# A change to a kernel

A Trainium2 kernel in Tile. Each change is traced through the code before it is run; then its result is given, and at the end why.

## The inputs

From the reference program:

~~~python
kernel_name = 'mk_gnn_ffn_d1_gnn_r8_61fc6c'
~~~

The reference program's inputs, by name, type and shape:

~~~text
x: float32 [384, 1024]
src: int32 [12288]
dst: int32 [12288]
edge_type_5: int32 [12288]
L0_gnn_edge_type_weights: float32 [4]
L0_gnn_wq: float32 [1024, 1024]
L0_gnn_bq: float32 [1024]
L0_gnn_wk: float32 [1024, 1024]
L0_gnn_bk: float32 [1024]
L0_gnn_wv: float32 [1024, 1024]
L0_gnn_bv: float32 [1024]
L0_gnn_wiq: float32 [1024, 1024]
L0_gnn_biq: float32 [1024]
L0_gnn_wik: float32 [1024, 1024]
L0_gnn_bik: float32 [1024]
L0_gnn_wiv: float32 [1024, 1024]
L0_gnn_biv: float32 [1024]
L0_gnn_wo: float32 [1024, 1024]
L0_gnn_bo: float32 [1024]
L0_ffn_w1_w: float32 [512, 1024]
L0_ffn_w1_s: float32 [512]
L0_ffn_w2_w: float32 [512, 1024]
L0_ffn_w2_s: float32 [512]
L0_ffn_h1_w: float32 [512, 512]
L0_ffn_h1_s: float32 [512]
L0_ffn_h2_w: float32 [512, 512]
L0_ffn_h2_s: float32 [512]
L0_ffn_w3_w: float32 [1024, 512]
L0_ffn_w3_s: float32 [1024]
~~~

## The kernel

This version passes the check below.

~~~python
from contextlib import ExitStack
import concourse.bass as bass
import concourse.tile as tile
from concourse import mybir
from concourse.masks import make_identity
from concourse._compat import with_exitstack
FP = mybir.dt.float32
BF = mybir.dt.bfloat16
HF = mybir.dt.float16
I32 = mybir.dt.int32
AF = mybir.ActivationFunctionType
ALU = mybir.AluOpType
N = 384
F = 1024
FH = 512
E = 12288
H = 16
D = 64
P = 128
NT = N // P
KF = F // P
KH = FH // P
NCOL = E // P
DEEP = 2
CHUNK = 8
CELLS = N * N
EPS = 1e-5
FAR = 1e30
BQ, BK, BV, BIQ, BIK, W1S, W2S, H1S, H2S = 0, 8, 16, 24, 32, 40, 44, 48, 52
NVEC = 56
@with_exitstack
def gnn_ffn_kernel(ctx: ExitStack, tc: tile.TileContext, x, edges, etw, vecs, rows,
                   wq, wiq, wk, wik, wv, wiv, wo, w1, w2, h1, h2, w3, out):
    nc = tc.nc
    const = ctx.enter_context(tc.tile_pool(name="const", bufs=1))
    wpool = ctx.enter_context(tc.tile_pool(name="weights", bufs=4))
    act = ctx.enter_context(tc.tile_pool(name="act", bufs=1))
    stage = ctx.enter_context(tc.tile_pool(name="stage", bufs=2))
    small = ctx.enter_context(tc.tile_pool(name="small", bufs=4))
    ps_mm = ctx.enter_context(tc.tile_pool(name="ps_mm", bufs=3, space=bass.MemoryType.PSUM))
    engines = mybir.EngineType
    order = ctx.enter_context(ExitStack())
    order.enter_context(tc.manual_schedule(
        engines={engines.SP, engines.Activation, engines.DVE, engines.PE}))
    wt = const.tile([P, 4], FP, name="wt")
    nc.scalar.dma_start(wt, bass.AP(tensor=etw.tensor, offset=etw.offset, ap=[[0, P], [1, 4]]))
    ed = const.tile([P, 3, NCOL], I32, name="ed")
    nc.scalar.dma_start(ed, edges)
    xs = act.tile([P, NT, F], FP, name="xs")
    for t in range(NT):
        nc.sync.dma_start(xs[:, t, :], x[t * P:(t + 1) * P, :])
    vec = const.tile([P, NVEC], FP, name="vec")
    nc.scalar.dma_start(vec, vecs)
    row = const.tile([P, 3, F], FP, name="row")
    def load_rows():
        nc.sync.dma_start(row, bass.AP(tensor=rows.tensor, offset=rows.offset,
                                       ap=[[0, P], [F, 3], [1, F]]))
    def load_w(name, parts):
        w = wpool.tile([P, 8 * FH], FP, tag="w", name=name)
        views, at = [], 0
        for src, c0, c1 in parts:
            k, n = src.shape[0] // P, c1 - c0
            v = w[:, at:at + k * n].rearrange("p (k n) -> p k n", k=k)
            tc.keep_in_program_order(
                nc.sync.dma_start(v, src[:, c0:c1].rearrange("(k p) n -> p k n", p=P)))
            views.append(v)
            at += k * n
        return views
    ident = const.tile([P, P], FP, name="ident")
    make_identity(nc, ident)
    eps = const.tile([P, 1], FP, name="eps")
    nc.vector.memset(eps, EPS)
    negw = const.tile([P, 4], FP, name="negw")
    biqs = const.tile([P, KF], FP, name="biqs")
    nmask = const.tile([P, NT, N], FP, name="nmask")
    def moments(t):
        st = small.tile([P, 2, 6], FP, name="st")
        for i in range(2):
            nc.vector.bn_stats(st[:, i, :], xs[:, t, i * FH:(i + 1) * FH])
        mv = small.tile([P, 2], FP, name="mv")
        nc.vector.bn_aggr(mv, st.rearrange("p a b -> p (a b)"))
        sd = small.tile([P, 1], FP, name="sd")
        nc.scalar.activation(sd, mv[:, 1:2], AF.Sqrt, bias=eps, scale=1.0)
        rs = small.tile([P, 1], FP, name="rs")
        nc.vector.reciprocal(rs, sd)
        mr = small.tile([P, 1], FP, name="mr")
        nc.vector.scalar_tensor_tensor(mr, mv[:, 0:1], -1.0, rs, op0=ALU.mult, op1=ALU.mult)
        return mv, rs, mr
    def layernorm_T(t):
        mv, rs, mr = moments(t)
        xn = stage.tile([P, F], FP, tag="stage", name="xn")
        nc.vector.tensor_scalar(xn[:, :FH], xs[:, t, :FH], mv[:, 0:1], rs,
                                op0=ALU.subtract, op1=ALU.mult)
        nc.scalar.activation(xn[:, FH:], xs[:, t, FH:], AF.Identity, bias=mr, scale=rs)
        return xn
    def transpose_in(xn, t, dst):
        for g in range(2):
            pt = ps_mm.tile([P, 4, P], FP, tag="mm", name="pt")
            for i in range(4):
                k = 4 * g + i
                nc.tensor.transpose(pt[:, i, :], xn[:, k * P:(k + 1) * P], ident)
            nc.scalar.copy(dst[:, 4 * g:4 * g + 4, t * P:(t + 1) * P], pt)
    def matmul_T(w, src, o):
        nk = w.shape[1]
        ps = ps_mm.tile([P, 512], FP, tag="mm", name="ps")
        for k in range(nk):
            nc.tensor.matmul(ps[:, :N], lhsT=w[:, k, o * P:(o + 1) * P], rhs=src[:, k, :],
                             start=(k == 0), stop=(k == nk - 1))
        return ps[:, :N]
    def matmul_R(w, src, t):
        nk = w.shape[1]
        ps = ps_mm.tile([P, 512], FP, tag="mm", name="ps")
        for k in range(nk):
            nc.tensor.matmul(ps[:, :w.shape[2]], lhsT=src[:, k, t * P:(t + 1) * P], rhs=w[:, k, :],
                             start=(k == 0), stop=(k == nk - 1))
        return ps[:, :w.shape[2]]
    halves = lambda name, w: [(f"{name}{i}", [(w, i * FH, (i + 1) * FH)]) for i in range(2)]
    plan = (halves("wq", wq) + halves("wiq", wiq) + halves("wv", wv) + halves("wiv", wiv)
            + halves("wk", wk) + halves("wik", wik) + halves("wo", wo)
            + [("w1", [(w1, 0, FH)]), ("w2", [(w2, 0, FH)]),
               ("h12", [(h1, 0, FH), (h2, 0, FH)]), ("w3", [(w3, 0, F)])])
    queue = []
    def prefetch():
        if plan:
            queue.append(load_w(*plan.pop(0)))
    prefetch()
    q2T = act.tile([P, KF, N], FP, name="q2T")
    k2T = act.tile([P, KF, N], FP, name="k2T")
    v2 = act.tile([P, NT, F], FP, name="v2")
    xT = act.tile([P, KF, N], FP, tag="xT", name="xT")
    with tc.tile_pool(name="edge", bufs=1) as ep, tc.tile_pool(name="krow", bufs=2) as krp, \
            tc.tile_pool(name="table", bufs=1, space=bass.MemoryType.DRAM) as dram:
        tab = dram.tile([CELLS + DEEP * P, 1], FP, name="tab")
        keyd = dram.tile([NCOL, P], FP, name="keyd")
        nc.gpsimd.memset(nmask, 0.0)
        for t in range(NT):
            nc.gpsimd.affine_select(nmask[:, t, :], nmask[:, t, :], pattern=[[1, N]], base=-t * P,
                                    channel_multiplier=-1, compare_op=ALU.not_equal, fill=1.0)
        jp = ep.tile([P, DEEP * P], I32, name="jp")
        nc.gpsimd.iota(jp, pattern=[[1, DEEP * P]], base=0, channel_multiplier=-1)
        spare = ep.tile([P, CHUNK], FP, name="spare")
        nc.gpsimd.iota(spare, pattern=[[0, CHUNK // DEEP], [P, DEEP]], base=CELLS,
                       channel_multiplier=1, allow_small_or_imprecise_dtypes=True)
        sp = ep.tile([P, 4, 4], FP, name="sp")
        nc.vector.scalar_tensor_tensor(sp[:, 0, :], wt, -1.0, wt, op0=ALU.mult, op1=ALU.max)
        nc.scalar.activation(sp[:, 1, :], sp[:, 0, :], AF.Exp, scale=-1.0)
        nc.scalar.activation(sp[:, 2, :], sp[:, 1, :], AF.Ln, bias=1.0, scale=1.0)
        later = ep.tile([P, DEEP * P], FP, name="later")
        nc.vector.tensor_scalar(later, jp, 0.0, None, op0=ALU.is_gt)
        bare = ep.tile([P, NT, N], FP, name="bare")
        nc.vector.tensor_scalar(bare, nmask, 0.0, FAR, op0=ALU.is_equal, op1=ALU.mult)
        edf = ep.tile([P, 2, NCOL], FP, name="edf")
        nc.vector.tensor_copy(edf, ed[:, 0:2, :])
        key = ep.tile([P, NCOL], FP, name="key")
        nc.vector.scalar_tensor_tensor(key, edf[:, 0, :], float(N), edf[:, 1, :],
                                       op0=ALU.mult, op1=ALU.add)
        kt = ps_mm.tile([P, 512], FP, tag="mm", name="kt")
        nc.tensor.transpose(kt[:NCOL, :P], key, ident)
        xn = [layernorm_T(0)]
        keyr = ep.tile([NCOL, P], FP, name="keyr")
        nc.vector.tensor_copy(keyr, kt[:NCOL, :P])
        nc.sync.dma_start(keyd, keyr)
        for t in range(NT):
            if t + 1 < NT:
                xn.append(layernorm_T(t + 1))
            transpose_in(xn[t], t, xT)
        nc.vector.scalar_tensor_tensor(sp[:, 3, :], wt, 0.0, sp[:, 2, :], op0=ALU.max, op1=ALU.add)
        nc.vector.tensor_scalar(negw, sp[:, 3, :], -1.0, None, op0=ALU.mult)
        nc.vector.scalar_tensor_tensor(bare, nmask, negw[:, 3:4], bare, op0=ALU.mult, op1=ALU.add)
        cells = tab[:CELLS, 0].rearrange("(t p m) -> p t m", t=NT, p=P)
        cnt = ep.tile([P, NCOL], FP, name="cnt")
        cell = ep.tile([P, NCOL], I32, name="cell")
        val = ep.tile([P, NCOL], FP, name="val")
        def values():
            ty = ep.tile([P, NCOL], I32, name="ty")
            nc.vector.tensor_scalar(ty, ed[:, 2, :], 3.0, None, op0=ALU.add)
            ty3 = ep.tile([P, NCOL], I32, name="ty3")
            nc.vector.tensor_single_scalar(ty3, ty, 3, op=ALU.bitwise_and)
            for j in range(4):
                vj = ep.tile([P, NCOL], FP, tag="vj", name="vj")
                nc.vector.tensor_scalar(vj if j else val, ty3, float(j), negw[:, j:j + 1],
                                        op0=ALU.is_equal, op1=ALU.mult)
                if j:
                    nc.vector.tensor_add(val, val, vj)
        def keys(c0):
            n = min(CHUNK + DEEP - 1, NCOL - c0)
            kr = krp.tile([P, CHUNK + DEEP - 1, P], FP, tag="kr", name="kr")
            src = keyd[c0:c0 + n, :]
            nc.sync.dma_start(kr[:, :n, :], bass.AP(tensor=src.tensor, offset=src.offset,
                                                    ap=[[0, P], [P, n], [1, P]]))
            return kr.rearrange("p c j -> p (c j)")
        def targets(c0, krf):
            for j in range(CHUNK):
                c = c0 + j
                w = min(DEEP, NCOL - c) * P
                jk = krp.tile([P, DEEP * P], BF, tag="jk", name="jk")
                nc.vector.scalar_tensor_tensor(jk[:, :w], krf[:, j * P:j * P + w], key[:, c:c + 1],
                                               later[:, :w], op0=ALU.is_equal, op1=ALU.mult,
                                               accum_out=cnt[:, c:c + 1])
            s = slice(c0, c0 + CHUNK)
            lost = krp.tile([P, CHUNK], FP, tag="lost", name="lost")
            nc.vector.scalar_tensor_tensor(lost, cnt[:, s], 0.0, spare, op0=ALU.is_gt, op1=ALU.mult)
            nc.vector.tensor_tensor(cell[:, s], key[:, s], lost, op=ALU.max)
        sent = []
        def after(ins, earlier):
            tc.add_manual_dep(ins, earlier.name, mybir.DependencyInfo(
                mybir.DependencyClass.Sync, mybir.DependencyReason.DATA), reason="table")
        def scatter(c0):
            for c in range(c0, c0 + CHUNK):
                i = nc.gpsimd.indirect_dma_start(
                    out=tab, in_=val[:, c:c + 1], in_offset=None,
                    out_offset=bass.IndirectOffsetOnAxis(ap=cell[:, c:c + 1], axis=0)).ins
                for other in sent[-DEEP + 1:]:
                    tc.declare_no_dep(i, other, reason="no cell in common")
                if len(sent) >= DEEP:
                    after(i, sent[-DEEP])
                sent.append(i)
        nc.vector.tensor_scalar(biqs, vec[:, BIQ:BIQ + KF], -0.125, None, op0=ALU.mult)
        for c0 in range(0, NCOL, CHUNK):
            kr = keys(c0)
            if c0 == 0:
                nc.sync.dma_start(cells, bare)
                prefetch()
            targets(c0, kr)
            if c0 == 0:
                values()
            scatter(c0)
            if c0 in (2 * CHUNK, 5 * CHUNK):
                prefetch()
        load_rows()
        read = nc.gpsimd.dma_start(nmask, cells).ins
        for i in sent[-DEEP:]:
            after(read, i)
        def project(src, name, bias, dst=None, scale=1.0):
            if dst is None:
                dst = act.tile([P, KF, N], FP, tag="t", name=name, bufs=2)
            for half in range(2):
                (w,) = queue.pop(0)
                for i in range(4):
                    o = 4 * half + i
                    ps = matmul_T(w, src, i)
                    nc.scalar.activation(dst[:, o, :], ps, AF.Identity, bias=bias[:, o:o + 1],
                                         scale=scale)
                prefetch()
            return dst
        qT = project(xT, "qT", vec[:, BQ:])
        project(qT, "q2T", biqs, dst=q2T, scale=-0.125)
        vT = project(xT, "vT", vec[:, BV:])
        for half in range(2):
            (w,) = queue.pop(0)
            c = slice(half * FH, (half + 1) * FH)
            for t in range(NT):
                ps = matmul_R(w, vT, t)
                nc.vector.tensor_add(v2[:, t, c], ps, row[:, 0, c])
            prefetch()
        for t in range(NT):
            tc.keep_in_program_order(
                nc.gpsimd.tensor_add(xs[:, t, :], xs[:, t, :], row[:, 1, :]))
        kT = project(xT, "kT", vec[:, BK:])
    wik = [queue.pop(0)[0] for _ in range(2)]
    aT = act.tile([P, KF, N], FP, tag="xT", name="aT")
    with tc.tile_pool(name="attn", bufs=1) as ap, \
            tc.tile_pool(name="ps_sc", bufs=2, space=bass.MemoryType.PSUM) as ps_sc, \
            tc.tile_pool(name="ps_pt", bufs=3, space=bass.MemoryType.PSUM) as ps_pt:
        pTs = [act.tile([P, KF, N], FP, tag="t", name="pTa", bufs=2),
               ap.tile([P, 2 * NT, N], FP, name="pTb")]
        es, dens = {}, {}
        def project_k2():
            for o in range(KF):
                ps = ps_mm.tile([P, 512], FP, tag="mm", name="ps")
                for k in range(KF):
                    nc.tensor.matmul(ps[:, :N], lhsT=wik[o // 4][:, k, o % 4 * P:(o % 4 + 1) * P],
                                     rhs=kT[:, k, :], start=(k == 0), stop=(k == KF - 1))
                    if k == KF - 1:
                        nc.scalar.activation(k2T[:, o, :], ps[:, :N], AF.Identity,
                                             bias=vec[:, BIK + o:BIK + o + 1])
                        if o % 4 == 3:
                            prefetch()
                    yield
        def scores(u):
            pair, t = divmod(u, NT)
            out = []
            for j in range(2):
                sc = ps_sc.tile([P, 512], FP, tag="sc", name="sc")
                r = slice(j * D, (j + 1) * D)
                nc.tensor.matmul(sc[:, :N], lhsT=q2T[r, pair, t * P:(t + 1) * P],
                                 rhs=k2T[r, pair, :], start=True, stop=True)
                out.append(sc)
            return out
        def exponentials(u, scs):
            t = u % NT
            es[u] = []
            dens[u] = small.tile([P, 2], FP, name="den")
            for j, sc in enumerate(scs):
                s = ap.tile([P, N], FP, tag="s", name="s", bufs=3)
                lo = small.tile([P, 1], FP, name="lo")
                nc.vector.tensor_tensor_reduce(s, sc[:, :N], nmask[:, t, :], 1.0, 3e38,
                                               op0=ALU.add, op1=ALU.min, accum_out=lo)
                e = ap.tile([P, N], FP, tag="e", name="e", bufs=6)
                nc.scalar.activation(e, s, AF.Exp, bias=lo, scale=-1.0,
                                     accum_out=dens[u][:, j:j + 1])
                es[u].append(e)
        def normalised(u):
            rd = small.tile([P, 2], FP, name="rd")
            nc.vector.reciprocal(rd, dens.pop(u))
            for j, e in enumerate(es[u]):
                nc.vector.tensor_scalar(e, e, rd[:, j:j + 1], None, op0=ALU.mult)
        def transposed(u):
            pair, t = divmod(u, NT)
            out = []
            for j, e in enumerate(es.pop(u)):
                pt = ps_pt.tile([P, NT, P], FP, tag="pt", name="pp")
                for m in range(NT):
                    nc.tensor.transpose(pt[:, m, :], e[:, m * P:(m + 1) * P], ident)
                out.append((pTs[pair % 2][:, j * NT:(j + 1) * NT, t * P:(t + 1) * P], pt))
            return out
        def weighted(pair):
            av = ps_mm.tile([P, 512], FP, tag="mm", name="av")
            for m in range(NT):
                for j in range(2):
                    h = 2 * pair + j
                    nc.tensor.matmul(av[j * D:(j + 1) * D, :N], lhsT=v2[:, m, h * D:(h + 1) * D],
                                     rhs=pTs[pair % 2][:, j * NT + m, :],
                                     start=(m == 0), stop=(m == NT - 1))
            nc.scalar.copy(aT[:, pair, :], av[:, :N])
        units = H // 2 * NT
        k2 = project_k2()
        done = 0
        for _ in range(2 * KF):
            next(k2)
        for u in range(units + 3):
            scs = scores(u) if u < units else None
            pt = transposed(u - 2) if 2 <= u < units + 2 else None
            if pt:
                nc.scalar.copy(*pt[0])
            if 1 <= u <= units:
                normalised(u - 1)
            if scs:
                exponentials(u, scs)
            if pt:
                nc.vector.tensor_copy(*pt[1])
            if u >= 3 and (u - 3) % NT == NT - 1:
                weighted((u - 3) // NT)
            share = min((u + 1) * 6 * KF // (units - 4), 6 * KF)
            for _ in range(share - done):
                next(k2)
            done = share
        for _ in k2:
            pass
    order.close()
    for half in range(2):
        (w,) = queue.pop(0)
        c = slice(half * FH, (half + 1) * FH)
        for t in range(NT):
            ps = matmul_R(w, aT, t)
            nc.vector.tensor_add(xs[:, t, c], ps, xs[:, t, c])
        prefetch()
    x2T = act.tile([P, KF, N], FP, tag="xT", name="x2T")
    for t in range(NT):
        transpose_in(layernorm_T(t), t, x2T)
    (w1s,), (w2s,) = queue.pop(0), queue.pop(0)
    g1 = act.tile([P, KF, N], FP, tag="t", name="g1", bufs=2)
    for o in range(KH):
        p1 = matmul_T(w1s, x2T, o)
        sl = stage.tile([P, N], FP, tag="sl", name="sl")
        nc.scalar.activation(sl, p1, AF.Silu, scale=vec[:, W1S + o:W1S + o + 1])
        p2 = matmul_T(w2s, x2T, o)
        nc.vector.scalar_tensor_tensor(g1[:, o, :], p2, vec[:, W2S + o:W2S + o + 1], sl,
                                       op0=ALU.mult, op1=ALU.mult)
    for w, s in zip(queue.pop(0), (H1S, H2S)):
        g2 = act.tile([P, KF, N], FP, tag="t", name="g2", bufs=2)
        for o in range(KH):
            ps = matmul_T(w, g1, o)
            nc.scalar.activation(g2[:, o, :], ps, AF.Gelu, scale=vec[:, s + o:s + o + 1])
        g1 = g2
    (w3s,) = queue.pop(0)
    parts = [(t, c, FH) for t in range(NT) for c in range(0, F, FH)]
    t, c, n = parts.pop()
    for t, c, n in parts + [(t, c, n // 2), (t, c + n // 2, n // 2)]:
        ps = matmul_R(w3s[:, :, c:c + n], g1, t)
        y = stage.tile([P, FH], FP, tag="stage", name="y")
        nc.vector.tensor_mul(y[:, :n], ps, row[:, 2, c:c + n])
        nc.vector.tensor_add(y[:, :n], y[:, :n], xs[:, t, c:c + n])
        nc.sync.dma_start(out[t * P:(t + 1) * P, c:c + n], y[:, :n])
def kernel(**inputs):
    import numpy as np
    import concourse.bacc as bacc
    from concourse.bass_utils import run_bass_kernel_spmd
    a = {k: np.asarray(v) for k, v in inputs.items()}
    g = lambda n: a["L0_gnn_" + n]
    f = lambda n: a["L0_ffn_" + n]
    T = lambda w: np.ascontiguousarray(w.T)
    col = lambda v: v.reshape(-1, P).T
    ins = {
        "x": np.ascontiguousarray(a["x"]),
        "edges": np.ascontiguousarray(np.stack(
            [a[n].reshape(NCOL, P).T for n in ("src", "dst", "edge_type_5")], axis=1)),
        "etw": np.ascontiguousarray(g("edge_type_weights")),
        "vecs": np.ascontiguousarray(np.concatenate(
            [col(g(n)) for n in ("bq", "bk", "bv", "biq", "bik")]
            + [col(f(n)) for n in ("w1_s", "w2_s", "h1_s", "h2_s")], axis=1)),
        "rows": np.ascontiguousarray(np.stack([g("biv"), g("bo"), f("w3_s")])),
        **{n: T(g(n)) for n in ("wq", "wiq", "wk", "wik", "wv", "wiv", "wo")},
        **{n: T(f(n + "_w")) for n in ("w1", "w2", "h1", "h2", "w3")},
    }
    nc = bacc.Bacc("TRN2", target_bir_lowering=False, num_devices=1)
    args = [nc.dram_tensor(f"in_{n}", v.shape, mybir.dt.from_np(v.dtype), kind="ExternalInput").ap()
            for n, v in ins.items()]
    out = nc.dram_tensor("out", (N, F), FP, kind="ExternalOutput").ap()
    with tile.TileContext(nc) as tc:
        gnn_ffn_kernel(tc, *args, out)
    r = run_bass_kernel_spmd(nc, [{f"in_{n}": v for n, v in ins.items()}], core_ids=[0])
    return r.results[0]["out"]
~~~

## The check

Each version is built for the chip and then run in the instruction-level simulator with its race detector on. The run must end, and the outputs must be finite and agree with the reference within bounds. A version can fail by a data race, a semaphore race, a deadlock, NaN or inf, wrong values, a read of memory that it has not written, or a refusal by the build. The simulator fills memory that was never written with NaN and refuses most reads of bytes that still belong to an earlier tile. Tile gives a tile its slot at its first write; tiles of one tag take their slots in the order in which the code first writes them, while other ready work may be reordered; a deadlock over slots is found when the kernel is built.

## Change 1, to the kernel above

~~~diff
--- before.py
+++ after.py
@@ -5,6 +5,7 @@
 from concourse.masks import make_identity
 from concourse._compat import with_exitstack
 FP = mybir.dt.float32
+FR = mybir.dt.float32r
 BF = mybir.dt.bfloat16
 HF = mybir.dt.float16
 I32 = mybir.dt.int32
@@ -55,14 +56,15 @@
     def load_rows():
         nc.sync.dma_start(row, bass.AP(tensor=rows.tensor, offset=rows.offset,
                                        ap=[[0, P], [F, 3], [1, F]]))
-    def load_w(name, parts):
-        w = wpool.tile([P, 8 * FH], FP, tag="w", name=name)
+    def load_w(name, parts, rounded=False):
+        w = wpool.tile([P, 8 * FH], FR if rounded else FP, tag="w", name=name)
         views, at = [], 0
         for src, c0, c1 in parts:
             k, n = src.shape[0] // P, c1 - c0
             v = w[:, at:at + k * n].rearrange("p (k n) -> p k n", k=k)
+            queue = nc.gpsimd if rounded else nc.sync
             tc.keep_in_program_order(
-                nc.sync.dma_start(v, src[:, c0:c1].rearrange("(k p) n -> p k n", p=P)))
+                queue.dma_start(v, src[:, c0:c1].rearrange("(k p) n -> p k n", p=P)))
             views.append(v)
             at += k * n
         return views
@@ -70,6 +72,8 @@
     make_identity(nc, ident)
     eps = const.tile([P, 1], FP, name="eps")
     nc.vector.memset(eps, EPS)
+    ones = const.tile([P, 1], FP, name="ones")
+    nc.vector.memset(ones, 1.0)
     negw = const.tile([P, 4], FP, name="negw")
     biqs = const.tile([P, KF], FP, name="biqs")
     nmask = const.tile([P, NT, N], FP, name="nmask")
@@ -116,9 +120,10 @@
         return ps[:, :w.shape[2]]
     halves = lambda name, w: [(f"{name}{i}", [(w, i * FH, (i + 1) * FH)]) for i in range(2)]
     plan = (halves("wq", wq) + halves("wiq", wiq) + halves("wv", wv) + halves("wiv", wiv)
-            + halves("wk", wk) + halves("wik", wik) + halves("wo", wo)
-            + [("w1", [(w1, 0, FH)]), ("w2", [(w2, 0, FH)]),
-               ("h12", [(h1, 0, FH), (h2, 0, FH)]), ("w3", [(w3, 0, F)])])
+            + halves("wk", wk) + halves("wik", wik) + halves("wo", wo))
+    ffn = [("w1", [(w1, 0, FH)]), ("w2", [(w2, 0, FH)]),
+           ("h12", [(h1, 0, FH), (h2, 0, FH)]), ("w3", [(w3, 0, F)])]
+    early = []
     queue = []
     def prefetch():
         if plan:
@@ -231,6 +236,19 @@
         read = nc.gpsimd.dma_start(nmask, cells).ins
         for i in sent[-DEEP:]:
             after(read, i)
+        bits = ep.tile([P, FH], I32, name="bits")
+        nc.vector.memset(bits, 0)
+        pieces = [(w, i) for w in (w1, w2, h1, h2, w3)
+                  for i in range(w.shape[0] * w.shape[1] // (P * F))]
+        def inspect(n):
+            for _ in range(min(n, len(pieces))):
+                w, i = pieces.pop(0)
+                raw = stage.tile([P, F], FP, tag="stage", name="raw")
+                nc.sync.dma_start(raw, bass.AP(tensor=w.tensor, offset=w.offset + i * P * F,
+                                               ap=[[F, P], [1, F]]))
+                for h in range(2):
+                    nc.vector.tensor_tensor(bits, bits, raw[:, h * FH:(h + 1) * FH].bitcast(I32),
+                                            op=ALU.bitwise_or)
         def project(src, name, bias, dst=None, scale=1.0):
             if dst is None:
                 dst = act.tile([P, KF, N], FP, tag="t", name=name, bufs=2)
@@ -244,8 +262,11 @@
                 prefetch()
             return dst
         qT = project(xT, "qT", vec[:, BQ:])
+        inspect(4)
         project(qT, "q2T", biqs, dst=q2T, scale=-0.125)
+        inspect(6)
         vT = project(xT, "vT", vec[:, BV:])
+        inspect(6)
         for half in range(2):
             (w,) = queue.pop(0)
             c = slice(half * FH, (half + 1) * FH)
@@ -257,6 +278,18 @@
             tc.keep_in_program_order(
                 nc.gpsimd.tensor_add(xs[:, t, :], xs[:, t, :], row[:, 1, :]))
         kT = project(xT, "kT", vec[:, BK:])
+        n = FH
+        while n > 1:
+            n //= 2
+            nc.vector.tensor_tensor(bits[:, :n], bits[:, :n], bits[:, n:2 * n], op=ALU.bitwise_or)
+        nc.vector.tensor_single_scalar(bits[:, 0:1], bits[:, 0:1], 0xFFF, op=ALU.bitwise_and)
+        bitf = ep.tile([P, 1], FP, name="bitf")
+        nc.vector.tensor_copy(bitf, bits[:, 0:1])
+        fl = ps_mm.tile([P, 512], FP, tag="mm", name="fl")
+        nc.tensor.matmul(fl[:1, :1], lhsT=bitf, rhs=ones, start=True, stop=True)
+        flag = const.tile([1, 1], I32, name="flag")
+        nc.vector.tensor_copy(flag, fl[:1, :1])
+        low_bits = nc.values_load(flag[0:1, 0:1], min_val=0, max_val=P * 0xFFF)
     wik = [queue.pop(0)[0] for _ in range(2)]
     aT = act.tile([P, KF, N], FP, tag="xT", name="aT")
     with tc.tile_pool(name="attn", bufs=1) as ap, \
@@ -275,7 +308,7 @@
                         nc.scalar.activation(k2T[:, o, :], ps[:, :N], AF.Identity,
                                              bias=vec[:, BIK + o:BIK + o + 1])
                         if o % 4 == 3:
-                            prefetch()
+                            early.append(load_w(*ffn[o // 4], rounded=True))
                     yield
         def scores(u):
             pair, t = divmod(u, NT)
@@ -347,41 +380,102 @@
             done = share
         for _ in k2:
             pass
+    wos = [queue.pop(0)[0] for _ in range(2)]
+    def rest(fast):
+        act_dt = FR if fast else FP
+        n_parts = 2 if fast else 1
+        def operand(kf, name, tag, **kw):
+            a = act.tile([P, n_parts * kf, N], act_dt, tag=tag, name=name, **kw)
+            return [a[:, i * kf:(i + 1) * kf, :] for i in range(n_parts)]
+        def operands(kf, name, tags):
+            return [act.tile([P, kf, N], act_dt, tag=tags[i], name=name) for i in range(n_parts)]
+        def remainder(lo, full, hi):
+            nc.vector.tensor_tensor(lo, full, hi.bitcast(FP), op=ALU.subtract)
+        def order_of(nk):
+            return ([(i, k) for i in range(n_parts) for k in range(nk - 1)]
+                    + [(i, nk - 1) for i in range(n_parts)])
+        def mm_T(w, src, o):
+            ps = ps_mm.tile([P, 512], FP, tag="mm", name="ps")
+            todo = order_of(w.shape[1])
+            for i, k in todo:
+                nc.tensor.matmul(ps[:, :N], lhsT=w[:, k, o * P:(o + 1) * P], rhs=src[i][:, k, :],
+                                 start=(i, k) == todo[0], stop=(i, k) == todo[-1])
+            return ps[:, :N]
+        def mm_R(w, src, t):
+            n = w.shape[2]
+            ps = ps_mm.tile([P, 512], FP, tag="mm", name="ps")
+            todo = order_of(w.shape[1])
+            for i, k in todo:
+                nc.tensor.matmul(ps[:, :n], lhsT=src[i][:, k, t * P:(t + 1) * P], rhs=w[:, k, :],
+                                 start=(i, k) == todo[0], stop=(i, k) == todo[-1])
+            return ps[:, :n]
+        def project_out(t):
+            for half in range(2):
+                c = slice(half * FH, (half + 1) * FH)
+                ps = matmul_R(wos[half], aT, t)
+                nc.vector.tensor_add(xs[:, t, c], ps, xs[:, t, c])
+        def transpose_x2(xn, t):
+            for g in range(2):
+                pt = ps_mm.tile([P, 4, P], FP, tag="mm", name="pt")
+                for i in range(4):
+                    k = 4 * g + i
+                    nc.tensor.transpose(pt[:, i, :], xn[:, k * P:(k + 1) * P], ident)
+                to = [x[:, 4 * g:4 * g + 4, t * P:(t + 1) * P] for x in x2T]
+                nc.scalar.copy(to[0], pt)
+                if fast:
+                    remainder(to[1], pt, to[0])
+        x2T = operands(KF, "x2T", ("q2T", "k2T"))
+        xn = []
+        for t in range(NT):
+            project_out(t)
+            xn.append(layernorm_T(t))
+            if t:
+                transpose_x2(xn[t - 1], t - 1)
+        if not fast:
+            plan.extend(ffn)
+            for _ in range(len(ffn)):
+                prefetch()
+        transpose_x2(xn[-1], NT - 1)
+        if fast:
+            (w1s,), (w2s,) = early
+            h12, (w3s,) = [load_w(*p, rounded=True) for p in ffn[2:]]
+        else:
+            (w1s,), (w2s,), h12, (w3s,) = [queue.pop(0) for _ in ffn]
+        g = operand(KH, "g1", "t", bufs=2)
+        for o in range(KH):
+            p1 = mm_T(w1s, x2T, o)
+            sl = stage.tile([P, N], FP, tag="sl", name="sl")
+            nc.scalar.activation(sl, p1, AF.Silu, scale=vec[:, W1S + o:W1S + o + 1])
+            p2 = mm_T(w2s, x2T, o)
+            full = stage.tile([P, N], FP, tag="gf", name="gf") if fast else g[0][:, o, :]
+            nc.vector.scalar_tensor_tensor(full, p2, vec[:, W2S + o:W2S + o + 1], sl,
+                                           op0=ALU.mult, op1=ALU.mult)
+            if fast:
+                nc.scalar.copy(g[0][:, o, :], full)
+                remainder(g[1][:, o, :], full, g[0][:, o, :])
+        for i, (w, s) in enumerate(zip(h12, (H1S, H2S))):
+            g2 = operand(KH, "g2", "t", bufs=2)
+            for o in range(KH):
+                ps = mm_T(w, g, o)
+                full = stage.tile([P, N], FP, tag="gf", name="gf") if fast else g2[0][:, o, :]
+                nc.scalar.activation(full, ps, AF.Gelu, scale=vec[:, s + o:s + o + 1])
+                if fast:
+                    nc.vector.tensor_copy(g2[0][:, o, :], full)
+                    remainder(g2[1][:, o, :], full, g2[0][:, o, :])
+            g = g2
+        parts = [(t, c, FH) for t in range(NT) for c in range(0, F, FH)]
+        t, c, n = parts.pop()
+        for t, c, n in parts + [(t, c, n // 2), (t, c + n // 2, n // 2)]:
+            ps = mm_R(w3s[:, :, c:c + n], g, t)
+            y = stage.tile([P, FH], FP, tag="stage", name="y")
+            nc.vector.tensor_mul(y[:, :n], ps, row[:, 2, c:c + n])
+            nc.vector.tensor_add(y[:, :n], y[:, :n], xs[:, t, c:c + n])
+            nc.sync.dma_start(out[t * P:(t + 1) * P, c:c + n], y[:, :n])
+    with tc.If(low_bits == 0, preferred_fallthrough_block=True) as exact:
+        rest(True)
+    with exact.Else():
+        rest(False)
     order.close()
-    for half in range(2):
-        (w,) = queue.pop(0)
-        c = slice(half * FH, (half + 1) * FH)
-        for t in range(NT):
-            ps = matmul_R(w, aT, t)
-            nc.vector.tensor_add(xs[:, t, c], ps, xs[:, t, c])
-        prefetch()
-    x2T = act.tile([P, KF, N], FP, tag="xT", name="x2T")
-    for t in range(NT):
-        transpose_in(layernorm_T(t), t, x2T)
-    (w1s,), (w2s,) = queue.pop(0), queue.pop(0)
-    g1 = act.tile([P, KF, N], FP, tag="t", name="g1", bufs=2)
-    for o in range(KH):
-        p1 = matmul_T(w1s, x2T, o)
-        sl = stage.tile([P, N], FP, tag="sl", name="sl")
-        nc.scalar.activation(sl, p1, AF.Silu, scale=vec[:, W1S + o:W1S + o + 1])
-        p2 = matmul_T(w2s, x2T, o)
-        nc.vector.scalar_tensor_tensor(g1[:, o, :], p2, vec[:, W2S + o:W2S + o + 1], sl,
-                                       op0=ALU.mult, op1=ALU.mult)
-    for w, s in zip(queue.pop(0), (H1S, H2S)):
-        g2 = act.tile([P, KF, N], FP, tag="t", name="g2", bufs=2)
-        for o in range(KH):
-            ps = matmul_T(w, g1, o)
-            nc.scalar.activation(g2[:, o, :], ps, AF.Gelu, scale=vec[:, s + o:s + o + 1])
-        g1 = g2
-    (w3s,) = queue.pop(0)
-    parts = [(t, c, FH) for t in range(NT) for c in range(0, F, FH)]
-    t, c, n = parts.pop()
-    for t, c, n in parts + [(t, c, n // 2), (t, c + n // 2, n // 2)]:
-        ps = matmul_R(w3s[:, :, c:c + n], g1, t)
-        y = stage.tile([P, FH], FP, tag="stage", name="y")
-        nc.vector.tensor_mul(y[:, :n], ps, row[:, 2, c:c + n])
-        nc.vector.tensor_add(y[:, :n], y[:, :n], xs[:, t, c:c + n])
-        nc.sync.dma_start(out[t * P:(t + 1) * P, c:c + n], y[:, :n])
 def kernel(**inputs):
     import numpy as np
     import concourse.bacc as bacc
~~~

### Trace

1. The diff, in order.
- Adds `FR`. `load_w` gains `rounded`: an FR tile of the same 16384 bytes in tag "w", with the DMA on `nc.gpsimd`. Its local name `queue` hides the outer list only inside `load_w`.
- Adds `ones` in `const`.
- `plan` loses the four FFN entries to `ffn`. `early` is a new list.
- Adds `bits` [128,512] I32, `pieces` and `inspect(n)` with `raw` in tag "stage". It is called with 4, 6 and 6.
- After kT come the OR fold, the mask 0xFFF, `bitf`, the matmul `fl` in tag "mm", `flag` and `values_load`.
- `project_k2` appends rounded loads to `early`.
- The tail becomes `rest(fast)`, traced once in `tc.If` and once in `Else`. x2T moves to tags "q2T"/"k2T", and "gf" is new. `order.close()` comes last.

2. Is the FR load legal? The source is FP and the destination FR. The Trainium skill's DMA page says a float32r destination always casts and that casts belong to GpSimd. `queue = nc.gpsimd if rounded else nc.sync` meets that.

3. Does `inspect` cover every weight? w1 is 1024*512/131072 = 4 pieces, w2 4, h1 2, h2 2, w3 4, so 16 in all. The calls take 4+6+6 = 16. Each raw tile is 128x1024, with both 512-column halves ORed. Piece 0 starts at offset 0 and the last w3 piece at 3*131072, ending at the tensor's end. `nc.vector.memset(bits, 0)` writes before the first OR. The SP loads wait on two stage slots that earlier PE transposes or DVE instructions free, so they form no cycle.

4. Is the flag computed correctly? n runs 256, 128, down to 1, and the halves never overlap. After the mask the value is at most 4095. The sum over 128 partitions is at most 524160, below 2^24, and is zero only if every value is zero. `bitf` and `ones` are both written. `fl[:1,:1]` uses one mm bank and DVE evacuates it. The flag is exact.

5. Does SBUF fit? In bytes per partition with 32-byte padding:
- const: 32+1152+224+12288+512+32+32+32+4608+32+32 = 18976.
- weights: 65536.
- act: xs, q2T, k2T, v2, xT at 12288 each, plus t at 24576, give 86016.
- stage: 8192+3072+3072 = 14336.
- small: 256+896 = 1152.
- These sum to 186016.
- attn adds 9216+4608+9216 = 23040, giving 209056.
- edge is 12800 and krow 10304, giving 209120.
The usable space is about 208 KiB, so both phases fit, provided the default tag of `q2T` is its name, as the default-tag rule says. PSUM is 3+2+3 = 8 banks in the attention phase, unchanged.

6. Are the fast operands legal and initialised? x2T[0] is written by `nc.scalar.copy(to[0], pt)` with an FR output. x2T[1] comes from `remainder`, which has one PSUM input and one SBUF input, as the VectorE rule allows. g1 and g2 are [P,8,N] FR, with 0..3 the high part and 4..7 the low part. All eight planes are written before `mm_T` or `mm_R` reads them. Both operands of each fast matmul are FR, and both operands of each slow one are FP. `order_of(8)` gives 7+7+2 = 16 steps, with start on the first and stop on the last, in one bank per group.

7. Is precision kept? The fast branch runs only when the low 12 bits of every FFN weight are zero, and the activation is split into high plus remainder. No gross error is visible.

8. Weight slots up to the branch. Prefetches are 1 initially, 1 at c0=0, 2 at 16 and 40, then 2 each in qT, q2T, vT, the v2 loop and kT, so 14, exactly `plan`. Twelve are popped through `wik`, leaving wo0 and wo1. At o=3 the early w1 takes wik0's slot just after its last matmul. At o=7 w2 takes wik1's slot. On entry to the branch all four slots are held by wo0, wo1, w1 and w2.

9. Slots inside the If block. `project_out(0..2)` reads wos. Then `h12, (w3s,) = [load_w(*p, rounded=True) for p in ffn[2:]]` first writes a fifth and a sixth tile, so two slots must be released inside the block. Can w1 or w2 give one? No: g1's `mm_T(w1s, ...)` and `mm_T(w2s, ...)` come later, and PE keeps program order since `order.close()` is last.
Can wo0 or wo1? Their last use in this block has passed, but `rest(False)` traces `matmul_R(wos[half], aT, t)` again in the Else block. Tile makes one release per tile, depending on all its accessors. That set includes the Else reads.

10. Could the Else reads be scheduled first? An If block is scheduled as a discrete unit, so its instructions cannot interleave with those outside, and the Else follows it. The h12 load therefore waits for a release that follows instructions after its own block. GpSimd DMA reordering within the block does not help, as no slot becomes free at all: h12 needs a slot, w1 and w2 are released after g1, and w3 has the same need. If h12 waited for w1's release, reordering might let g1 go first, since w1 and w2's last accessors lie in this block.

11. That last point corrects step 9. The h12 load is on GpSimd, so the load itself need not block PE's g1 matmuls. Are w1 and w2 free after g1, so that h12 and w3 take those slots? Their accessors are the early DMAs and the If block's matmuls only, so a release inside the block is conceivable. Tile orders first writes within the tag, and h12 and w3 are next, which is consistent. However `load_w` wraps its DMA in `tc.keep_in_program_order`. No later Pool work is needed by g1, so that alone gives no cycle. Deadlock then depends on whether the scheduler takes releases inside a branch, which the printed lines do not show.

12. The Else block. It loads four new tiles after three `project_out` calls. wo0 and wo1 have passed their last reads there. If h12 and w3 of the fast branch are released by the end of the If, their two slots are free. Stage tiles follow the same two-buffer rotation in both traces: xn0 and xn1, then xn2 after xn0's transposes.

13. Other tags across the branch. The "t" tag in fast holds g1, g2, g2 with two buffers, and the third follows the last reads of g1. Those reads are PE matmuls of the first g2, earlier in program order. aT and xs are never reallocated, so sharing them between branches needs no slot.

14. Weighing. Arithmetic, coverage, space and operand types close. The one weak place is the weight pool around the branch: wo0 and wo1 are read in both blocks and cannot be released by the If, while the fast branch needs two more of four slots. The remaining route runs through releases of w1 and w2 in the middle of the If. With release placement tied to branch boundaries, the build would find a slot deadlock. The forecast is that deadlock, held with moderate confidence.

Verdict before the run: it deadlocks (chance of passing: 48 in 100).

### Result

The version deadlocked.

~~~text
DeadlockException: Deadlock detected!
Tile h12_2305 (needed by I-2306, InstDMACopy from kernel.py::67) is waiting for a slot of tag 'w' of pool 'weights' (bufs=4); all of that tag's slots are held by w1_1538, w2_1989, wo0_1222, wo1_1264.
If the tiles on a line above must be live at the same time, raise bufs= for their tag or give some of them another tag.
  line 504, in kernel: with tile.TileContext(nc) as tc:
~~~

## Trying a fix

Steps 8 and 9 found this. The four holders named, w1_1538, w2_1989, wo0_1222 and wo1_1264, are step 8's four, and h12_2305 is step 9's fifth tile. Step 11's way out through w1 and w2 did not open. A repair must bring no "w" tile into the branches: `rest(False)` loads four "w" tiles as well, so `project_out` belongs before the If, and both branches load their own weights.

~~~diff
--- before.py
+++ after.py
@@ -124,5 +124,4 @@
     ffn = [("w1", [(w1, 0, FH)]), ("w2", [(w2, 0, FH)]),
            ("h12", [(h1, 0, FH), (h2, 0, FH)]), ("w3", [(w3, 0, F)])]
-    early = []
     queue = []
     def prefetch():
@@ -308,6 +307,4 @@
                         nc.scalar.activation(k2T[:, o, :], ps[:, :N], AF.Identity,
                                              bias=vec[:, BIK + o:BIK + o + 1])
-                        if o % 4 == 3:
-                            early.append(load_w(*ffn[o // 4], rounded=True))
                     yield
         def scores(u):
@@ -382,4 +379,9 @@
             pass
     wos = [queue.pop(0)[0] for _ in range(2)]
+    for t in range(NT):
+        for half in range(2):
+            c = slice(half * FH, (half + 1) * FH)
+            ps = matmul_R(wos[half], aT, t)
+            nc.vector.tensor_add(xs[:, t, c], ps, xs[:, t, c])
     def rest(fast):
         act_dt = FR if fast else FP
@@ -410,9 +412,4 @@
                                  start=(i, k) == todo[0], stop=(i, k) == todo[-1])
             return ps[:, :n]
-        def project_out(t):
-            for half in range(2):
-                c = slice(half * FH, (half + 1) * FH)
-                ps = matmul_R(wos[half], aT, t)
-                nc.vector.tensor_add(xs[:, t, c], ps, xs[:, t, c])
         def transpose_x2(xn, t):
             for g in range(2):
@@ -425,21 +422,13 @@
                 if fast:
                     remainder(to[1], pt, to[0])
+        loaded = [load_w(*p, rounded=fast) for p in ffn]
         x2T = operands(KF, "x2T", ("q2T", "k2T"))
         xn = []
         for t in range(NT):
-            project_out(t)
             xn.append(layernorm_T(t))
             if t:
                 transpose_x2(xn[t - 1], t - 1)
-        if not fast:
-            plan.extend(ffn)
-            for _ in range(len(ffn)):
-                prefetch()
         transpose_x2(xn[-1], NT - 1)
-        if fast:
-            (w1s,), (w2s,) = early
-            h12, (w3s,) = [load_w(*p, rounded=True) for p in ffn[2:]]
-        else:
-            (w1s,), (w2s,), h12, (w3s,) = [queue.pop(0) for _ in ffn]
+        (w1s,), (w2s,), h12, (w3s,) = loaded
         g = operand(KH, "g1", "t", bufs=2)
         for o in range(KH):
~~~

All 14 tiles of `plan` have their last reads before the If, so all four "w" slots are free on entry. Each branch writes exactly four weight tiles and reads them only inside itself, which fits bufs=4 even if slots pass on only at a block's end. SBUF totals do not change. The price is the early load of w1 and w2. What stays open is what the deadlock hid: semaphores around the branch, float32r rules of the build, and accuracy. Chance of passing: 70 in 100.

The patched version passed the check.

The pass confirms that all fourteen `plan` tiles leave their slots before the If and that four weight tiles then fit each branch; the patched version was not run on a chip. Moving `project_out` cures the fault but gives up its interleaving with the layernorms. "A repair must bring no "w" tile into the branches" is stronger than the runs show: only the If reads w1 and w2. Dropping `early` and its overlap with attention adds order that no run showed to be needed.

## Why change 1 failed

The deciding rules are the language's: a release depends on all accessors of a tile, and an If block is scheduled as one unit. So an outer tile that both traces of `rest` read, as wo0 and wo1 are, stays held through the first. The other two holders, w1 and w2, are written before the If and read in the If alone, by g1 matmuls, so they stay held through it as well. The patch changes both pairs at once, so its pass does not separate them. Before the change there was no branch: each load into tag "w" was traced after the last read of the tile whose slot it took, so four buffers sufficed.

On a chip. The build stops while the instructions are being ordered, so no program exists and nothing reaches a chip.

The trace in hindsight. The forecast was right. Step 9 decided it, and steps 2, 5 and 8 hold on a recount. Step 10 says "no slot becomes free at all"; step 11 withdraws it, but the message bears step 10 out. Step 11's "the load itself need not block PE's g1 matmuls" did not help: no slot came from w1 or w2 in the middle of the block, since both are written before it. Step 12's two free slots in the Else need the fast branch's tiles to be released by the end of the If, and the pass supports that for tiles written inside it. The deadlocked build ran nothing of steps 3, 4, 6 and 7 in the simulator. The patched version keeps those lines and passed, though the result does not say which branch ran.

To carry over. When a tail is traced twice for If and Else, count the pool slots held on entry, and treat every outer tile that either trace reads as held through the whole first block. Then check that each new tile written inside finds a slot without relying on an outer tile that is read inside.
